# A change to a kernel

A Trainium2 kernel in raw Bass. Each change is traced through the code before it is run; then its result is given, and at the end why.

## The inputs

The reference program's inputs, by name, type and shape:

~~~text
x: float32 [4, 1024, 256]
ctx_1024: float32 [4, 77, 256]
mask_Bx1xSxS2_if1: int32 [4, 1, 1024, 77]
L0_attn_Wq: float32 [256, 256]
L0_attn_Wk: float32 [256, 256]
L0_attn_Wv: float32 [256, 256]
L0_attn_Wf1: float32 [256, 16]
L0_attn_Wf2: float32 [16, 256]
L0_attn_Wg: float32 [256, 16]
L0_attn_Wo1: float32 [256, 16]
L0_attn_Wo2: float32 [16, 256]
L0_attn_ln_w: float32 [256]
L0_attn_Wout: float32 [256, 256]
L0_xattn_Wq: float32 [256, 256]
L0_xattn_Wk: float32 [256, 256]
L0_xattn_Wv: float32 [256, 256]
L0_xattn_Wo: float32 [256, 256]
L0_xattn_bo: float32 [256]
L0_ffn_centroids: float32 [8, 256]
L0_ffn_routing_bias: float32 [8]
L0_ffn_Wfc_r: float32 [8, 1024, 256]
L0_ffn_Wproj_r: float32 [8, 256, 1024]
L0_ffn_Wfc_sh: float32 [2, 1024, 256]
L0_ffn_Wproj_sh: float32 [2, 256, 1024]
~~~

## The kernel

This version passes the check below. Parts that the changes do not touch are left out, as marked.

~~~python
from contextlib import ExitStack
import concourse.bass as bass
from concourse import mybir
F32 = mybir.dt.float32
I32 = mybir.dt.int32
ALU = mybir.AluOpType
ACT = mybir.ActivationFunctionType
AX = mybir.AxisListType
B, N, D = 4, 1024, 256
H, HD = 16, 16
SK = 77
NSH, NR, F = 2, 8, 1024
NE = NSH + NR
P = 128
KC = D // P
# ... lines 16 to 20 left out
CH = 2
NV = 2 * CH
NCH = 32
SB = CH * NCH
NSB = N // SB
R = P // SB
Q = P // NCH
# ... lines 28 to 37 left out
QK = 2
MAX_PASSES = W // P
LN_EPS = 1e-5
NORM_EPS = 1e-12
QSCALE = HD ** -0.5
MASKED = 1e30
MAX_ALL = 2 * W // P + NR - 1
REGION = MAX_ALL + 2
# ... lines 46 to 52 stand in the diff
LAY_KEPT = LAY + 2 * CH
KC_SLOTS = W_COL, K_COL, V_COL, E_COL, XK_COL = range(5)
EXPERTS = range(NE)
LATE = NE - 5
REST = NE - 2
# ... lines 58 to 60 left out
def decoder_layer(nc, x, xT, ctxT, mask, wkv, wqr, wf1, wf2, wg, wo1, wo2, ln_w, wout,
                  cqT, ckT, cvT, coT, cbo, centT, rbias, wfcT, wpT, out):
    with ExitStack() as ctx:
# ... lines 64 to 68 left out
        before, ones = sb("before", [P, P]), sb("ones", [P, P])
        head_mask = sb("head_mask", [P, 8])
        pair_mask = sb("pair_mask", [P, QK])
        neg_half, neg_one, ln_eps = sb("neg_half", [P, H]), sb("neg_one", [P, H]), sb("ln_eps", [P, B])
# ... lines 73 to 75 left out
        w_kv = sb("w_kv", [P, KC, 2 * D])
        w_q = sb("w_q", [P, KC, D])
        w_f1 = sb("w_f1", [P, KC, HD])
        low_rank = sb("low_rank", [4 * HD + 1, D])
        w_f2, w_o2, c_bo = low_rank[0:HD], low_rank[2 * HD:3 * HD], low_rank[4 * HD:4 * HD + 1]
        w_g = sb("w_g", [P, KC, H])
        w_o1 = sb("w_o1", [P, KC, HD])
        w_out = sb("w_out", [P, KC, D])
        lnw = sb("lnw", [P, KC])
        c_q = sb("c_q", [P, KC, D])
        c_o = sb("c_o", [P, KC, D])
        cent = sb("cent", [P, KC, 2, NR])
        r_bias = sb("r_bias", [1, B, 2, NR])
        keys = sb("keys", [P, KC, B, QK, SK])
        vals = sb("vals", [SK, B, H // 2, 3 * HD])
        pair_ones = sb("pair_ones", [SK, 3 * HD])
# ... lines 92 to 95 left out
        imask = sb("imask", [P, B, SK], I32)
        cap = sb("cap", [P, B, SK])
        probs = sb("probs", [P, B, H, SK])
        least = sb("least", [P, B, H])
        eT = sb("eT", [P, H, P])
# ... lines 101 to 134 left out
        xtp = sb("xtp", [P, KC, B, SB])
        xf1T = sb("xf1T", [HD, CH, P])
        graw = sb("graw", [P, CH, H])
        vec = sb("vec", [P, CH, 5, D])
        fbuf = sb("fbuf", [P, CH, D])
        qbuf = sb("qbuf", [P, CH, D])
        beta = sb("beta", [P, CH, H])
        zp = sb("zp", [P, CH, D])
        fk = vec[:, :, E_COL]
        tree = sb("tree", [P, CH, H, 8])
        hsum = sb("hsum", [P, 4, CH, H])
        dots = sb("dots", [P, 2, CH, H])
        coef = sb("coef", [P, CH, H, NV])
# ... lines 148 to 156 left out
        otm = sb("otm", [P, CH, H, 2, HV])
        ps = ctx.enter_context(nc.psum_tensor("ps", [P, 8, 512], F32))
        in_rows = [nc.dram_tensor(f"in_rows{i}", (REGION * P, D), F32, kind="Internal").ap() for i in range(2)]
        out_rows = [nc.dram_tensor(f"out_rows{i}", (REGION * P, D), F32, kind="Internal").ap() for i in range(2)]
        ACC, UP, STATE, A0, A1, PRE = 0, 2, 4, 5, 6, 7
        TURNED = UP, UP + 1, A0
        WEIGHED = A1, PRE
        KV = A0, A1
        LOW = {False: (PRE, ACC), True: (PRE, UP + 1)}
        QUERY = {False: ACC + 1, True: UP}
# ... lines 167 to 173 stand in the diff
         route, w_done, picked, pos_ps, bounds_done, bounds_seen_pe, bounds_seen_act, gx_ps, gx_sb, xo1_ps,
         xo1_sb, gate_ps, gate_sb, gated, wout_scaled, gT_ps, gT_sb, wout_ps, x_plus, sh_ps, sh_gelu,
# ... lines 176 to 182 stand in the diff
            gated wout_scaled gT_ps gT_sb wout_ps x_plus sh_ps sh_gelu expert_used0 expert_used1 acc_ps
            acc_sb warm rows_done scattered xg_in turn_ps xg_sb up_ps gelu_done y_ps y_sb y_stored
            y_complete gathered combined rows_zeroed""".split())
        expert_in, expert_used = (expert_in0, expert_in1), (expert_used0, expert_used1)
        ln_stats, ln_seen, ln_mv, ln_rstd, ln_out = ([sem(f"{what}{kind}") for kind in range(4)] for what in
# ... lines 188 to 202 left out
        def prep_before(sb_at):
            return sb_at and sb_at * PREP + max(sb_at - KEEP, 0) * (PREP_KEPT - PREP) - (PREP - PREP_FIRST)
# ... lines 205 to 218 left out
        def _(sp):
            def load_xt(sb_at):
                if later(sb_at):
                    sp.wait_ge(prep_b_ps, sb_at * CH)
                for c in range(KC):
                    sp.dma_start(xtp[:, c], xT_v[:, c, :, sb_at * SB:(sb_at + 1) * SB] if isinstance(sb_at, int)
                                 else xT_v[:, c, :, bass.ds(sb_at * SB, SB)]).then_inc(xt_in, 16)
            def load_expert(i):
                sp.dma_start(fc[:, i % 2], wfc_v[i]).then_inc(expert_in[i % 2], 16)
                sp.dma_start(pj[:, i % 2], wp_v[i]).then_inc(expert_in[i % 2], 16)
            def load_tile(m):
                sp.dma_start(xin[:, :, :], one(x, m).rearrange("m g b d -> g (m b) d")).then_inc(tile_in, 16)
                sp.dma_start(imask[:, :, :], one(mask, m).rearrange("m g b k -> g (m b) k")).then_inc(mask_in, 16)
            def next_tile(m):
                sp.wait_ge(ln_out[LN_1], m * B)
                sp.wait_ge(cap_done, m)
                load_tile(m)
            def next_expert(m, i):
                sp.wait_ge(expert_used[i % 2], m * (NE // 2) + (i // 2 + 1))
                load_expert((i + 2) % NE)
            def store_tile(m):
                sp.wait_ge(ln_out[LN_3], m * B + B)
                sp.dma_start(one(out, m).rearrange("m g b d -> g (m b) d"), y_out[:, :, :]).then_inc(out_stored, 16)
            def store_o(sb_at):
                sp.wait_ge(o_ready, sb_at - (KEEP - 1))
                for i in range(CH):
                    n = max(-(-(O_FIRST - sb_at * SB - i) // CH), 0)
                    at = sb_at % R * SB + i
                    for b in range(B):
                        sp.dma_start(o_rows[at + CH * n:at + CH * (NCH - 1) + 1:CH, b],
                                     otm[b * NCH + n:(b + 1) * NCH, i].rearrange("n h a v -> n (h a v)")).then_inc(o_stored, 16)
            def period(p, m=None, f=None, load=None, bound=False, ahead=R, stores=(None,) * R):
                def xt(j):
# ... lines 252 to 259 left out
                xt(0)
                if bound:
# ... lines 262 to 267 left out
                    xt(1)
# ... lines 269 to 285 left out
                xt(1)
# ... lines 287 to 289 left out
                    store_tile(f)
                for e in EXPERTS[1:4]:
                    used(m, e)
                outputs(1)
                used(m, 4)
# ... lines 295 to 301 stand in the diff
                sp.dma_start(hT[:, 0:KC, b * SK:(b + 1) * SK], chunked(ctxT[b])).then_inc(ctx_in, 16)
            sp.dma_start(hT[:, 2].rearrange("p (c n) -> p c n", c=KC), chunked(ckT)).then_inc(ctx_in, 16)
# ... lines 304 to 310 stand in the diff
            sp.dma_start(r_bias[:, :, 1], row(rbias).unsqueeze(1).to_broadcast([1, B, NR])).then_inc(xattn_w_in, 16)
            sp.dma_start(lnw[:, :], ln_w.rearrange("(c p) -> p c", p=P), allow_slow_non_contiguous=True).then_inc(xattn_w_in, 16)
            load_expert(0)
            load_expert(1)
            sp.wait_ge(pool_const, 1)
            for dst in (*in_rows, *out_rows):
                sp.dma_start(dst.rearrange("(p r) d -> p r d", p=P), o_rows[:, 0:1].to_broadcast([P, REGION, D])
# ... lines 318 to 327 left out
            sp.wait_ge(out_stored, 16 * TILES + 1)
        @block.tensor
        def _(pe):
            mm = nc.tensor.matmul
            def prepare(sb_at, acc_busy=False):
                at = sb_at * CH
                low, query = LOW[acc_busy], QUERY[acc_busy]
                xt = [[xtp[:, c].rearrange("p b (n i) -> p i b n", i=CH)[:, i] for c in range(KC)] for i in range(CH)]
                pe.wait_ge(xt_in, sb_at * (16 * KC) + 16 * KC)
                if later(at):
                    pe.wait_ge(kv_sb, at)
                for i in range(CH):
                    for c in range(KC):
                        mm(ps[0:HD, low[i], 0:P], w_f1[:, c], xt[i][c], start=c == 0, stop=c == KC - 1)
                    for c in range(KC):
                        ins = mm(ps[:, low[i], P:P + H], xt[i][c], w_g[:, c], start=c == 0, stop=c == KC - 1)
                    ins.then_inc(prep_a_ps, 1)
                for i in range(CH):
                    for c in range(KC):
                        mm(ps[:, KV[i], :], xt[i][c], w_kv[:, c], start=c == 0, stop=c == KC - 1)
                    if isinstance(sb_at, int) and sb_at >= KEEP:
                        for c in range(KC):
                            mm(ps[:, query, i * D:(i + 1) * D], xt[i][c], w_q[:, c], start=c == 0, stop=c == KC - 1)
# ... lines 351 to 356 stand in the diff
                        i = nc.tensor.transpose(ps[:, A0 + c, b * P:(b + 1) * P], src[:, b, c * P:(c + 1) * P], ident[:, :])
                    i.then_inc(done, 1)
            def gate_rows(n):
                pe.wait_ge(tile_in, n * 16 + (FIRST_BOUND * 16 + 16))
                turn(xin, gx_ps)
                pe.wait_ge(gx_sb, n * 2 + 2)
                for c in range(KC):
                    i = mm(ps[2 * HD:3 * HD, A0, :], w_o1[:, c], xtf[:, c], start=c == 0, stop=c == KC - 1)
                i.then_inc(xo1_ps, 1)
                pe.wait_ge(xo1_sb, n + 1)
                for b in range(B):
                    i = mm(ps[:, A0 + b // 2, (b % 2) * D:(b % 2 + 1) * D], xo1T[:, b * P:(b + 1) * P], w_o2,
                           start=True, stop=True)
                i.then_inc(gate_ps, 1)
            def project_rows(n):
# ... lines 372 to 374 left out
                for b in range(B):
                    for c in range(KC):
                        i = mm(ps[:, A0 + b // 2, (b % 2) * D:(b % 2 + 1) * D], xtf[:, c, b * P:(b + 1) * P],
                               w_out[:, c], start=c == 0, stop=c == KC - 1)
                i.then_inc(wout_ps, 1)
            def queries(m):
# ... lines 381 to 383 left out
                for half in range(KC):
                    for c in range(KC):
                        i = mm(ps[:, A0 + half, :], c_q[:, c, half * P:(half + 1) * P], xtf[:, c],
# ... lines 387 to 389 left out
            def scores(m):
                for b in range(B):
                    for two in range(2):
                        if b:
                            pe.wait_ge(sc_sb, m * (2 * B) + (2 * b + two - 1))
                        for half in range(2):
                            for j in range(2):
                                rows = slice(QK * HD * (2 * two + j), QK * HD * (2 * two + j + 1))
                                i = mm(ps[:, (UP, A0)[two] + j, half * QK * SK:(half + 1) * QK * SK],
                                       qT[rows, half, b * P:(b + 1) * P], keys[rows, half, b].rearrange("p h k -> p (h k)"),
                                       start=True, stop=True, tile_position=(rows.start, 0))
                        i.then_inc(sc_ps, 1)
            def turn_weights(m, b):
                pe.wait_ge(exp_done, m * B + (b + 1))
                for q in range(H // QH):
                    nth = b * (H // QH) + q
                    if nth >= len(TURNED):
                        pe.wait_ge(eT_sb, m * (4 * B) + (nth - len(TURNED) + 1))
                    for h in range(QH):
                        i = nc.tensor.transpose(ps[0:SK, TURNED[nth % len(TURNED)], h * P:(h + 1) * P], probs[:, b, q * QH + h], ident[:, :])
                    i.then_inc(eT_ps, 1)
            def weigh_values(m, b):
# ... lines 412 to 414 left out
                for odd in range(2):
                    for c in range(KC):
                        for pair, bank, done in ((vals[:, b], WEIGHED[c], attT_ps), (pair_ones[:, :].unsqueeze(1).to_broadcast([SK, H // 2, 3 * HD]), ACC + c, spread_ps)):
# ... lines 418 to 421 left out
                            if b == B - 1 and odd:
                                i.then_inc(done, 1)
# ... lines 424 to 455 left out
            def shared(m, e, between=lambda: None, late=lambda: None):
# ... lines 457 to 460 left out
                def up(g):
                    pe.wait_ge(sh_gelu, m * (2 * FG) + (e * FG + g + 1))
                    for c in range(KC):
                        ins = mm(ps[:, UP + g % 2, :], fc[:, par, c, g * P:(g + 1) * P], x2T[:, c],
                                 start=c == 0, stop=c == KC - 1)
                    ins.then_inc(sh_ps, 1)
                def down(g, behind=lambda: None):
                    pe.wait_ge(sh_gelu, m * (2 * FG) + (e * FG + g + 3))
                    for b in range(B):
                        if b % 2 == 0:
                            behind()
                        ins = mm(ps[:, ACC + b // 2, (b % 2) * D:(b % 2 + 1) * D], hT[:, g % 4, b * P:(b + 1) * P], pj[:, par, g],
# ... lines 473 to 480 left out
                for g in range(4, FG):
                    ins = down(g, late)
                ins.then_inc(expert_used[par], 1)
# ... lines 484 to 541 left out
            def period(p, m=None, f=None, bound=False, preps=Q, upcoming=None, begun=False, begin=False):
# ... lines 543 to 545 left out
                def banks_read(q):
                    done = p * Q + (min(q, preps - 1) + CH + 1)
                    pe.wait_ge(kv_sb, min(done, NSB * CH) if isinstance(p, int) else done)
# ... lines 549 to 597 left out
                if m is not None:
# ... lines 599 to 601 left out
                    for e in own:
                        if begin and e == own[-1]:
                            pe.wait_ge(route, m * ROUTE + ROUTE)
                            pe.wait_ge(acc_sb, m * 2 + 3)
                            prepare((p + 1) * R + 1)
                        routed(m, e, *bounds_of[e])
                if m == LAST:
# ... lines 609 to 616 stand in the diff
                    i = mm(ps[:, UP + half, 0:B * SK], hT[:, 2, c * D + half * P:c * D + (half + 1) * P], hT[:, c, 0:B * SK],
                           start=c == 0, stop=c == KC - 1)
                i.then_inc(ctx_k_ps, 1)
            pe.wait_ge(kv_sb, CH)
            for b in range(B):
                for c in range(KC):
# ... lines 623 to 630 stand in the diff
                period(p, p, p - 1)
            period(4, 4, 3, begin=True)
            period(5, None, 4, upcoming=5, begun=True)
            period(6, 5, bound=True, upcoming=6, begin=True)
            period(7, 6, 5, bound=True, preps=CH, upcoming=7, begun=True)
            period(8, 7, 6, bound=True, preps=0)
        @block.scalar
        def _(act):
            fn = nc.scalar.activation
            def prepare(sb_at, acc_busy=False):
                at = sb_at * CH
                low, query = LOW[acc_busy], QUERY[acc_busy]
                for i in range(CH):
                    act.wait_ge(prep_a_ps, at + i + 1)
                    fn(xf1T[:, i], ps[0:HD, low[i], 0:P], ACT.Copy).then_inc(xf1_sb, 1)
                    fn(graw[:, i], ps[:, low[i], P:P + H], ACT.Copy).then_inc(xf1_sb, 1)
                act.wait_ge(xf1_sb, at * 2 + 2 * CH)
                if later(sb_at):
                    act.wait_ge(block_laid, laid_before(sb_at))
                fn(beta[:, :, :], graw[:, :, :], ACT.Sigmoid).then_inc(fq_sb, 1)
                for i in range(CH):
                    act.wait_ge(prep_b_ps, at + i + 1)
                    fn(fbuf[:, i], ps[:, low[i], D:2 * D], ACT.Sigmoid).then_inc(fq_sb, 1)
                if isinstance(sb_at, int) and sb_at >= KEEP:
# ... lines 655 to 660 stand in the diff
                    fn(dst[:, c], ps[:, A0 + c, :], ACT.Copy, scale=scale).then_inc(done, 1)
            def gate_rows(n):
                out_of_banks(xtf, gx_ps, gx_sb, n)
                act.wait_ge(xo1_ps, n + 1)
                fn(xo1T, ps[2 * HD:3 * HD, A0, :], ACT.Copy).then_inc(xo1_sb, 1)
                act.wait_ge(gate_ps, n + 1)
                fn(halves(gate[:, :, :]), ps[:, A0:A0 + 2, :], ACT.Sigmoid).then_inc(gate_sb, 1)
# ... lines 668 to 672 left out
            def scores(m):
                for b in range(B):
                    for two in range(2):
                        act.wait_ge(sc_ps, m * (2 * B) + (2 * b + two + 1))
                        first = (UP, A0)[two]
                        for half in range(2):
                            i = fn(probs[:, b, half * 8 + 4 * two:half * 8 + 4 * two + 4].rearrange("g (j q) k -> g j (q k)", j=2),
                                   ps[:, first:first + 2, half * QK * SK:(half + 1) * QK * SK], ACT.Copy)
                        i.then_inc(sc_sb, 1)
            def exponentials(m, b):
                if m in SHIFTED:
                    act.wait_ge(shifted, SHIFTED.index(m) * B + (b + 1))
                    fn(probs[:, b], probs[:, b], ACT.Exp, scale=-1.0).then_inc(exp_done, 1)
                    return
                act.wait_ge(min_done, m * B + (b + 1))
                for h in range(H):
                    i = fn(probs[:, b, h], probs[:, b, h], ACT.Exp, bias=least[:, b, h:h + 1], scale=-1.0)
                i.then_inc(exp_done, 1)
            def turn_weights(m, b):
                for q in range(H // QH):
                    nth = b * (H // QH) + q
                    act.wait_ge(eT_ps, m * (4 * B) + (nth + 1))
                    fn(eT[0:SK, q * QH:(q + 1) * QH].rearrange("k h g -> k (h g)"), ps[0:SK, TURNED[nth % len(TURNED)], :], ACT.Copy
                       ).then_inc(eT_sb, 1)
            def inverse_sums(m):
                for c in range(KC):
                    act.wait_ge(spread_ps, m * 2 + (c + 1))
                    fn(xtf[:, c], ps[:, ACC + c, :], ACT.Ln).then_inc(logged, 1)
                for c in range(KC):
                    act.wait_ge(logged, m * 2 + (c + 1))
                    fn(xtf[:, c], xtf[:, c], ACT.Exp, scale=-1.0).then_inc(spread_sb, 1)
            def router(m, between):
# ... lines 705 to 707 left out
                fn(rt[:, :, :].rearrange("g b e -> g (b e)"), ps[:, A0, 0:B * 2 * NR], ACT.Sigmoid).then_inc(rt_sb, 1)
            def weights(m):
                act.wait_ge(route, m * ROUTE + 14)
                fn(w_tok[:, m % 2, 0], rone[:, 4], ACT.Sigmoid).then_inc(w_done, 1)
                fn(w_tok[:, m % 2, 1], rone[:, 4], ACT.Sigmoid, scale=-1.0).then_inc(w_done, 1)
            def shared(m, e, between=lambda: None):
                for g in range(FG):
                    act.wait_ge(sh_ps, m * (2 * FG) + (e * FG + g + 1))
                    fn(hT[:, g % 4], ps[:, UP + g % 2, :], ACT.Gelu).then_inc(sh_gelu, 1)
# ... lines 717 to 726 left out
            def rows_turned(m, n):
                act.wait_ge(turn_ps, n)
                fn(xg[:, :, :].rearrange("p c n -> p (c n)"), ps[:, UP, 0:KC * P], ACT.Copy).then_inc(xg_sb, 1)
# ... lines 730 to 748 left out
            def routed(m, e, base, lo, hi):
                fn(tiny[:, :], tiny[:, :], ACT.Gelu).then_inc(warm, 1)
                with act.If(lo < hi), act.Fori(lo, hi) as n:
# ... lines 752 to 761 left out
                    fn(y[:, :], ps[:, UP + 1, 0:D], ACT.Copy).then_inc(y_sb, 1)
                    act.wait_ge(y_sb, n + 2)
                    act.dma_start(out_rows[m % 2][bass.ds(at * P, P)], y[:, :]).then_inc(y_stored, 16)
            def sums(m):
                act.wait_ge(acc_ps, m + 1)
                act.wait_ge(out_stored, m * 16 + 1)
                for a in range(2):
                    fn(halves(y_out[:, :, :])[:, a], ps[:, ACC + a, :], ACT.Copy).then_inc(acc_sb, 1)
# ... lines 770 to 777 left out
            def period(p, m=None, f=None, bound=False, preps=Q, upcoming=None, begun=False, begin=False):
                def prep(q):
                    if q < preps:
                        prepare(p * R + (q // CH + 1), bound and q > 0)
# ... lines 782 to 817 left out
                if m is not None:
                    own = EXPERTS[NSH:NE if m == LAST else REST if bound else LATE]
                    ahead = [None] * (len(own) - 1) + [lambda: prepare((p + 1) * R + 1)]
                    hi = routed_experts(m, own, ahead if begin else ())
                return hi
            act.sem_inc(sh_gelu, 2)
# ... lines 824 to 832 stand in the diff
            for p in range(1, FIRST_BOUND - 1):
                period(p, p, p - 1)
            period(4, 4, 3, begin=True)
            period(5, None, 4, upcoming=5, begun=True)
            period(6, 5, bound=True, upcoming=6, begin=True)
# ... lines 838 to 840 left out
        def _(pool):
# ... lines 842 to 864 left out
            def combine(m, part):
                wide = lambda a: a.unsqueeze(2).to_broadcast([P, B, D])
# ... lines 867 to 877 left out
            def centre(kind, m, src, dst):
                pool.wait_ge(ln_mv[kind], m * B + B)
                tt(dst[:, :], src[:, :], ln_of[kind][0][:, :, 0].unsqueeze(2).to_broadcast([P, B, D]), ALU.subtract).then_inc(ln_out[kind], B // 2)
            def scale(kind, m, dst):
                pool.wait_ge(ln_rstd[kind], m * 2 + 2)
                pool.wait_ge(ln_out[kind], m * B + B // 2)
                tt(dst[:, :], dst[:, :], ln_of[kind][1][:, :].unsqueeze(2).to_broadcast([P, B, D]), ALU.mult).then_inc(ln_out[kind], B // 2)
            def normalize(kind, m, src, dst):
# ... lines 886 to 893 left out
            def cap_scores(m, b):
                pool.wait_ge(cap_done, m + 1)
                pool.wait_ge(sc_sb, m * (2 * B) + (2 * b + 2))
                tt(probs[:, b], probs[:, b], cap[:, b].unsqueeze(1).to_broadcast([P, H, SK]), ALU.add).then_inc(capped, 1)
            def shift_scores(m, b):
                pool.wait_ge(min_done, m * B + (b + 1))
                tt(probs[:, b], probs[:, b], least[:, b].unsqueeze(2).to_broadcast([P, H, SK]), ALU.subtract).then_inc(shifted, 1)
            heads = lambda a: a.rearrange("p c (h d) -> p c h d", h=H)
            by_head = lambda a: a.unsqueeze(3).to_broadcast([P, a.shape[1], H, HD])
            def preparations(sb_at):
# ... lines 904 to 910 left out
                def k_square():
                    pool.wait_ge(kv_sb, sb_at * CH + CH)
# ... lines 913 to 954 left out
            def prepare(sb_at, i, op):
                if i:
                    pool.wait_ge(prep_pool, prep_before(sb_at) + i)
                op().then_inc(prep_pool, 1)
            def steps(sb_at, keep, following=True, jobs=(), late=False):
# ... lines 960 to 979 left out
                for c in range(NCH):
# ... lines 981 to 985 left out
                    if c >= first:
                        n, left = c - first, last - first
                        for i, op in ops[n * len(ops) // left:(n + 1) * len(ops) // left]:
                            prepare(sb_at + 1, i, op)
            consts = 0
            def const(ins):
                nonlocal consts
                consts += 1
                ins.then_inc(pool_set, 1)
            def ordered():
                pool.wait_ge(pool_set, consts)
            memset, select = nc.gpsimd.memset, nc.gpsimd.affine_select
            for dst, value in ((ident[:, :], 0.0), (twice[:, :], 0.0), (before[:, :], 1.0), (ones[:, :], 1.0), (head_mask[:, :], 1.0),
                               (lower[:, :, :], 1.0), (neg_half[:, :], -0.5), (neg_one[:, :], -1.0), (ln_eps[:, :], LN_EPS),
                               (o_rows[:, :, :], 0.0), (r_bias[:, :, 0], 0.0), (chosen[:, B], 0.0), (tiny[:, :], 0.0), (osum[:, :, :, :], 0.0), (coef[:, :, :, :], 0.0)):
                const(memset(dst, value))
            for dst, step, n, base in ((index8[:, :], 1, NR, -NR), (pass_at[:, :], P, MAX_PASSES, 0)):
                const(nc.gpsimd.iota(dst, pattern=[[step, n]], base=base, channel_multiplier=0,
# ... lines 1004 to 1012 left out
                         pattern=[[1, NR + 1], [-1, NR]], channel_multiplier=0))
            const(select(out=head_mask[:, :], in_=head_mask[:, :], compare_op=ALU.is_ge, fill=0.0, base=0, pattern=[[-HD, 8]],
                         channel_multiplier=1))
            ordered()
# ... lines 1017 to 1024 stand in the diff
                if bound:
                    jobs.append((at[LN_GATE], lambda: rsqrt(LN_GATE, m - FIRST_BOUND)))
                if m is not None:
                    if bound:
                        jobs += [(at[LN_1], lambda: rsqrt(LN_1, m)), (at[LN_2], lambda: rsqrt(LN_2, m))]
# ... lines 1030 to 1034 left out
                if f is not None:
                    jobs += [(at["gather"] + (i if bound or not keep else 2 * i), lambda i=i: gather(f, i)) for i in range(MOVES)]
                    jobs += [(at["combine"] + 2 * i, lambda i=i: combine(f, i)) for i in range(WEIGHTED)]
                    jobs += [(at[LN_3] + 1, lambda: rsqrt(LN_3, f)), (at[LN_3] + 2, lambda: centre(LN_3, f, y_out, y_out)),
                             (at[LN_3] + 4, lambda: scale(LN_3, f, y_out))]
# ... lines 1040 to 1068 left out
        def _(dve):
# ... lines 1070 to 1073 left out
            def layer_norm(t, at, kind, n, src, dst, ready=None):
                mv, rstd = ln_of[kind]
                if t == at:
                    if ready is not None:
                        dve.wait_ge(*ready)
                    for b in range(B):
                        nc.vector.bn_stats(stats[:, b], src[:, b]).then_inc(ln_stats[kind], 1)
# ... lines 1081 to 1089 left out
            def add_banks(t, at, dst, ready, done):
                for a in due(t, at, 2, 2):
                    dve.wait_ge(*ready)
                    tt(halves(dst)[:, a], ps[:, A0 + a, :], halves(dst)[:, a], ALU.add).then_inc(done, 1)
# ... lines 1094 to 1104 left out
            def minima(t, m, at):
                for b in range(B):
                    if t == at[b]:
                        if m >= FIRST_BOUND:
                            dve.wait_ge(cap_done, m + 1)
                            dve.wait_ge(sc_sb, m * (2 * B) + (2 * b + 2))
                            tt(probs[:, b], probs[:, b], cap[:, b].unsqueeze(1).to_broadcast([P, H, SK]), ALU.add).then_inc(capped, 1)
# ... lines 1112 to 1118 left out
            def routing(m, part):
# ... lines 1120 to 1125 left out
                def then(ins):
                    nonlocal n
                    n += 1
                    ins.then_inc(route, 1)
                def after():
                    dve.wait_ge(route, m * ROUTE + n)
# ... lines 1132 to 1154 left out
                if part == 4:
# ... lines 1156 to 1159 left out
                    then(tt(rbuf[:, 7], rbuf[:, 7], raw_s, ALU.mult))
                    after()
                    then(red(rone[:, 4], rbuf[:, 7], AX.X, ALU.add))
                if part == 5:
                    dve.wait_ge(pos_ps, m + 1)
                    total = count_ps[:, B * NR:B * NR + NR].unsqueeze(2).to_broadcast([P, NR, MAX_PASSES])
                    then(tt(over[:, :, :], total, pass_at[:, :].unsqueeze(1).to_broadcast([P, NR, MAX_PASSES]), ALU.is_gt))
                    after()
                    then(red(passes[:, :], over[:, :, :], AX.X, ALU.add))
                    after()
                    then(tt(lterm[:, :, :], lower[:, :, :], passes[:, :].unsqueeze(1).to_broadcast([P, NR + 1, NR]), ALU.mult))
                    after()
                    then(red(first_pass[:, :], lterm[:, :, :], AX.X, ALU.add))
                    after()
                    then(ts(first_row[:, :], first_pass[:, 0:NR], float(P), None, ALU.mult))
                    then(tt(edges[:, :], first_pass[0:1, :], pass_base[:, :].to_broadcast([1, NR + 1]), ALU.add))
                    after()
                    then(tt(rbuf[:, 0], count_ps[:, 0:B * NR].rearrange("g (b e) -> g b e", b=B),
                            first_row[:, :].unsqueeze(1).to_broadcast([P, B, NR]), ALU.add))
                    copy(bounds[:, :], edges[:, :]).then_inc(bounds_done, 1)
                    then(copy(pass_base[:, :], edges[:, NR:NR + 1]))
                if part == 6:
                    after()
                    then(tt(place[:, 0], first_hot, rbuf[:, 0], ALU.mult))
                    then(tt(place[:, 1], second_hot, rbuf[:, 0], ALU.mult))
                    after()
                    then(red(row_of[:, :, :], place[:, :, :, :], AX.X, ALU.add))
                    after()
                    copy(rows[:, m % 2], row_of[:, :, :]).then_inc(rows_done, 1)
                assert n == ROUTE_PARTS[part + 1]
            def attention_after(t, m, bound, at):
# ... lines 1191 to 1204 left out
                for part, lag in enumerate(ROUTE_LAGS):
# ... lines 1206 to 1209 left out
                    dve.wait_ge(combined, m * WEIGHTED + WEIGHTED)
                    layer_norm(0, 0, LN_3, m, y_out[:, :, :], None)
            def first_preparation():
                heads = lambda a: a.rearrange("p c (h d) -> p c h d", h=H)
# ... lines 1214 to 1220 stand in the diff
                    done += 1
                def after():
                    dve.wait_ge(prep_pool, done)
                def sums(dst):
                    after()
                    then(red(dst, heads(zp[:, :]), AX.X, ALU.add))
                def weighted(col, kind):
                    after()
                    then(tt(heads(zp[:, :]), vec[:, 1, col].rearrange("p (h d) -> p h d", h=H).unsqueeze(1).to_broadcast([P, CH, H, HD]),
# ... lines 1230 to 1241 stand in the diff
                then(tt(zp[:, :], fk[:, :], k, ALU.mult))
                then(tt(heads(w), heads(fk[:, :]), by_head(hsum[:, 3]), ALU.mult))
                sums(hsum[:, 2])
                then(tt(vec[:, 1, XK_COL], vec[:, 1, K_COL], fbuf[:, 0], ALU.mult))
                after()
                then(tt(hsum[:, 2], hsum[:, 2], hsum[:, 3], ALU.mult))
                after()
                then(tt(heads(zp[:, :]), heads(k), by_head(hsum[:, 2]), ALU.mult))
                after()
                then(tt(zp[:, :], zp[:, :], fk[:, :], ALU.add))
                after()
                then(tt(heads(e), heads(zp[:, :]), by_head(hsum[:, 3]), ALU.mult))
                for kind, col in enumerate((K_COL, E_COL)):
                    after()
                    then(tt(zp[:, :], z, by_step(vec[:, 1, col]), ALU.mult))
                    sums(dots[:, kind])
                then(tt(z, z, by_step(fbuf[:, 1]), ALU.mult))
                weighted(W_COL, 0)
# ... lines 1260 to 1265 stand in the diff
                def across(dst, src):
                    wide = src.unsqueeze(3).to_broadcast([P, src.shape[1], H, 2])
                    nc.vector.transpose(dst.rearrange("p n d -> p d n"), wide).then_inc(block_laid, 1)
                def by_d(src):
                    return src.rearrange("p (h d) -> p d h", h=H)
                dve.wait_ge(prep_pool, prep_before(sb_at + 1))
                for i in range(CH):
                    nc.vector.transpose(vrec[:, :, i].rearrange("p n v -> p v n"), vec[:, i, V_COL].rearrange("p (g v) -> p v g", v=HV)).then_inc(block_laid, 1)
                across(rec_g[:, :, :], by_d(fbuf[:, CH - 1]))
                for i in range(CH):
                    for kind in range(2):
                        across(rec_in[:, :, 2 * i + kind], by_d(vec[:, i, (XK_COL, E_COL)[kind]]))
                for i in range(CH):
                    for kind in range(2):
                        across(rec_out[:, :, :, 2 * i + kind], by_d(vec[:, i, (W_COL, K_COL)[kind]]))
# ... lines 1281 to 1286 left out
            def output_terms(sb_at, c, state):
                if pair_of(sb_at, c) > 1:
                    dve.wait_ge(o_sums, pair_of(sb_at, c) - 1)
                tt(oprod[:, c % (2 * PAIR)], state.unsqueeze(1).to_broadcast([P, CH, HV, EH]),
                   rec_q[:, c].unsqueeze(2).to_broadcast([P, CH, HV, EH]), ALU.mult).then_inc(o_terms, 1)
            def steps(sb_at, keep, after=lambda t: None):
                base = sb_at * (NCH * STEP) + 2
                dve.wait_ge(block_laid, laid_before(sb_at + 1))
                def place_v(c):
                    red(prod[:, :, :, :, HD].rearrange("p r (i k) v -> p k (r i) v", k=2)[:, 1],
                        vrec[:, c:c + PLACED].rearrange("p r i v -> p (r i) v").unsqueeze(3), AX.X, ALU.add).then_inc(v_placed, 1)
                place_v(0)
                for c in range(NCH):
                    at = base + c * STEP
                    old, new = (c - 1) % RING, c % RING
                    for h in range(2):
                        cols = slice(h * HC, (h + 1) * HC)
                        dve.wait_ge(step_done, at + (h - 1))
                        tt(prod[:, c % PLACED, :, cols, 0:HD],
                           SE[:, old, cols, 0:HD].unsqueeze(1).to_broadcast([P, NV, HC, HD]),
                           rec_in[:, c].unsqueeze(2).to_broadcast([P, NV, HC, HD]), ALU.mult).then_inc(step_done, 1)
# ... lines 1308 to 1314 left out
                    tt(terms[:, :, :, NV], SE[:, old, :, 0:HD],
                       rec_g[:, c].unsqueeze(1).to_broadcast([P, HV, HD]), ALU.mult).then_inc(decayed, 1)
                    for h in range(2):
                        cols = slice(h * HC, (h + 1) * HC)
                        dve.wait_ge(step_done, at + (3 + h))
                        tt(terms[:, cols, :, 0:NV],
                           SE[:, old, cols, HD:EH].unsqueeze(2).to_broadcast([P, HC, HD, NV]),
                           rec_out[:, c].unsqueeze(1).to_broadcast([P, HC, HD, NV]), ALU.mult).then_inc(step_done, 1)
# ... lines 1323 to 1333 left out
                    for i in range(CH):
                        after(c * CH + i)
            def last_outputs(sb_at):
# ... lines 1337 to 1339 left out
                for i in range(CH):
                    ins = nc.vector.transpose(otm[:, i].rearrange("p h a v -> p v (h a)"), osum[:, :, i].rearrange("p n v -> p v n"))
                ins.then_inc(o_ready, 1)
            def period(p, m=None, f=None, bound=False, keep=False):
                at = FREE_AT if not bound else BOUND_AT if f is None else LATER_AT
                def after(t):
                    if m is not None:
                        attention_after(t, m, bound, at)
                    if f is not None:
                        last_stats(t, f, at[LN_3])
                for j in range(R):
                    sb_at = p * R + j
                    kept = keep and sb_at >= KEEP
                    steps(sb_at, kept, lambda t: after(j * SB + t))
# ... lines 1354 to 1358 left out
                nc.vector.memset(SE[:, RING - 1, h * HC:(h + 1) * HC, 0:HD], 0.0).then_inc(step_done, 1)
            nc.vector.memset(prod[:, :, :, :, HD:HD + 2], 0.0).then_inc(dve_const, 1)
            nc.vector.memset(vals[:, :, :, :], 0.0).then_inc(dve_const, 1)
            nc.vector.memset(pass_base[:, :], 0.0).then_inc(dve_const, 1)
            for i in range(3):
# ... lines 1364 to 1381 stand in the diff
            for p in range(1, FIRST_BOUND - 1):
                period(p, p, p - 1)
            period(4, 4, 3)
            period(5, None, 4, keep=True)
            period(6, 5, bound=True, keep=True)
# ... lines 1387 to 1396 left out
def kernel(x, ctx_1024, mask_Bx1xSxS2_if1, L0_attn_Wq, L0_attn_Wk, L0_attn_Wv, L0_attn_Wf1, L0_attn_Wf2, L0_attn_Wg,
# ... lines 1398 to 1407 left out
    arrays = dict(
        x=tiled(x), xT=t(x), ctxT=t(ctx_1024), mask=tiled(mask),
        wkv=np.concatenate([np.asarray(L0_attn_Wk), np.asarray(L0_attn_Wv)], 1), wqr=L0_attn_Wq, wf1=L0_attn_Wf1,
        wf2=L0_attn_Wf2, wg=L0_attn_Wg, wo1=L0_attn_Wo1, wo2=L0_attn_Wo2, ln_w=L0_attn_ln_w, wout=L0_attn_Wout,
        cqT=t(L0_xattn_Wq), ckT=t(L0_xattn_Wk), cvT=t(L0_xattn_Wv), coT=t(L0_xattn_Wo), cbo=L0_xattn_bo,
        centT=t(L0_ffn_centroids), rbias=L0_ffn_routing_bias,
# ... lines 1414 to 1423 left out
~~~

## The check

Each version is built for the chip and then run in the instruction-level simulator with its race detector on. The run must end, and the outputs must be finite and agree with the reference within bounds. A version can fail by a data race, a semaphore race, a deadlock, NaN or inf, wrong values, a read of memory that it has not written, or a refusal by the build. The simulator fills memory that was never written with NaN and refuses most reads of bytes that still belong to an earlier tile.

## Change 1, to the kernel above

~~~diff
--- before.py
+++ after.py
@@ -46,7 +46,7 @@
 MOVES = 2 * B
 WEIGHTED = 4
 PREP, PREP_KEPT = 42, 58
-PREP_NORMS, PREP_FIRST = 10, 33
+PREP_FIRST = 27
 PREP_FROM, PREP_FROM_KEPT, PREP_FROM_SECOND, PREP_DONE_KEPT = 13, 5, 4, 29
 PREP_FROM_LATE, PREP_DONE_LATE = 10, 31
 LAY = CH + 2 * NV + 1
@@ -167,7 +167,7 @@
         SE = ps[:, STATE, 0:RING * HV * EH].rearrange("p (r v e) -> p r v e", r=RING, v=HV)
         count_ps = ps[:, PRE, P + H + H:P + H + H + (B + 1) * NR]
         (attn_w_in, xattn_w_in, ctx_in, xt_in, expert_in0, expert_in1, tile_in, mask_in, o_stored, out_stored,
-         pool_set, pool_const, dve_const, ctx_k_ps, ctx_v_ps, ctx_done, prep_a_ps, prep_b_ps, xf1_sb, fq_sb,
+         pool_set, pool_const, dve_const, ctx_k_ps, ctx_v_ps, ctx_done, first_ps, first_k, first_root, prep_a_ps, prep_b_ps, xf1_sb, fq_sb,
          kv_sb, sum_seen, prep_pool, block_laid, v_placed, step_done, decayed, o_terms, o_tree, o_sums, o_ready,
          cap_done, x1T_ps, x1T_sb, q_ps, q_sb, sc_ps, sc_sb, capped, min_done, shifted, exp_done, eT_ps,
          eT_sb, attT_ps, spread_ps, logged, spread_sb, attT_sb, wo_ps, resid, x2T_ps, doubled, x2T_sb, rt_ps, rt_sb,
@@ -176,7 +176,7 @@
          expert_used0, expert_used1, acc_ps, acc_sb, warm, rows_done, scattered, xg_in, turn_ps, xg_sb, up_ps,
          gelu_done, y_ps, y_sb, y_stored, y_complete, gathered, combined, rows_zeroed) = map(sem, """
             attn_w_in xattn_w_in ctx_in xt_in expert_in0 expert_in1 tile_in mask_in o_stored out_stored
-            pool_set pool_const dve_const ctx_k_ps ctx_v_ps ctx_done prep_a_ps prep_b_ps xf1_sb fq_sb kv_sb
+            pool_set pool_const dve_const ctx_k_ps ctx_v_ps ctx_done first_ps first_k first_root prep_a_ps prep_b_ps xf1_sb fq_sb kv_sb
             sum_seen prep_pool block_laid v_placed step_done decayed o_terms o_tree o_sums o_ready cap_done x1T_ps x1T_sb q_ps q_sb sc_ps sc_sb capped min_done shifted exp_done eT_ps eT_sb
             attT_ps spread_ps logged spread_sb attT_sb wo_ps resid x2T_ps doubled x2T_sb rt_ps rt_sb route w_done picked
             pos_ps bounds_done bounds_seen_pe bounds_seen_act gx_ps gx_sb xo1_ps xo1_sb gate_ps gate_sb
@@ -295,7 +295,7 @@
             sp.sem_inc(o_stored, 1)
             sp.sem_inc(out_stored, 1)
             load_xt(0)
-            for dst, src in ((w_f1, wf1), (w_g, wg), (w_kv, wkv), (w_q, wqr)):
+            for dst, src in ((w_kv, wkv), (w_f1, wf1), (w_g, wg)):
                 sp.dma_start(dst[:, :, :], chunked(src)).then_inc(attn_w_in, 16)
             sp.dma_start(w_f2, wf2).then_inc(attn_w_in, 16)
             for b in range(B):
@@ -304,7 +304,7 @@
             sp.dma_start(hT[:, 3].rearrange("p (c n) -> p c n", c=KC), chunked(cvT)).then_inc(ctx_in, 16)
             load_xt(1)
             load_tile(0)
-            for dst, src in ((c_q[:, :, :], cqT), (c_o[:, :, :], coT), (cent[:, :, 0], centT), (cent[:, :, 1], centT), (w_o1[:, :, :], wo1), (w_out[:, :, :], wout)):
+            for dst, src in ((c_q[:, :, :], cqT), (c_o[:, :, :], coT), (cent[:, :, 0], centT), (cent[:, :, 1], centT), (w_o1[:, :, :], wo1), (w_out[:, :, :], wout), (w_q[:, :, :], wqr)):
                 sp.dma_start(dst, chunked(src)).then_inc(xattn_w_in, 16)
             sp.dma_start(w_o2, wo2).then_inc(xattn_w_in, 16)
             sp.dma_start(c_bo, row(cbo)).then_inc(xattn_w_in, 16)
@@ -351,6 +351,27 @@
                 for i in range(CH):
                     pe.wait_ge(xf1_sb, (at + i) * 2 + 2)
                     mm(ps[:, low[i], D:2 * D], xf1T[:, i], w_f2, start=True, stop=True).then_inc(prep_b_ps, 1)
+            def prepare_first():
+                low = LOW[False]
+                xt = [[xtp[:, c].rearrange("p b (n i) -> p i b n", i=CH)[:, i] for c in range(KC)] for i in range(CH)]
+                def keys_or_values(half):
+                    for i in range(CH):
+                        for c in range(KC):
+                            ins = mm(ps[:, KV[half], i * D:(i + 1) * D], xt[i][c], w_kv[:, c, half * D:(half + 1) * D],
+                                     start=c == 0, stop=c == KC - 1)
+                    ins.then_inc(first_ps, 1)
+                pe.wait_ge(xt_in, 16 * KC)
+                for i in range(CH):
+                    for c in range(KC):
+                        mm(ps[0:HD, low[i], 0:P], w_f1[:, c], xt[i][c], start=c == 0, stop=c == KC - 1)
+                    for c in range(KC):
+                        ins = mm(ps[:, low[i], P:P + H], xt[i][c], w_g[:, c], start=c == 0, stop=c == KC - 1)
+                    ins.then_inc(prep_a_ps, 1)
+                keys_or_values(0)
+                for i in range(CH):
+                    pe.wait_ge(xf1_sb, i * 2 + 2)
+                    mm(ps[:, low[i], D:2 * D], xf1T[:, i], w_f2, start=True, stop=True).then_inc(prep_b_ps, 1)
+                keys_or_values(1)
             def turn(src, done):
                 for c in range(KC):
                     for b in range(B):
@@ -609,8 +630,8 @@
                     drained(m, bounds_of[NE - 1][1])
             pe.sem_inc(y_ps, 1)
             pe.wait_ge(pool_const, 1)
-            pe.wait_ge(attn_w_in, 5 * 16)
-            prepare(0)
+            pe.wait_ge(attn_w_in, 4 * 16)
+            prepare_first()
             pe.wait_ge(ctx_in, 6 * 16)
             for half in range(KC):
                 for c in range(KC):
@@ -623,8 +644,8 @@
                     i = mm(ps[0:SK, ACC + b // 2, (b % 2) * D:(b % 2 + 1) * D], hT[:, c, b * SK:(b + 1) * SK],
                            hT[:, 3, c * D:(c + 1) * D], start=c == 0, stop=c == KC - 1)
                 i.then_inc(ctx_v_ps, 1)
-            pe.wait_ge(xattn_w_in, 10 * 16)
-            pe.wait_ge(ctx_done, KC + 2 * B)
+            pe.wait_ge(xattn_w_in, 11 * 16)
+            pe.wait_ge(ctx_done, KC * QK + 2 * B)
             period(0, 0)
             pe.wait_ge(wout_scaled, KC)
             for p in range(1, FIRST_BOUND - 1):
@@ -655,6 +676,36 @@
                     fn(qbuf[:, :, :].rearrange("p i d -> p (i d)"), ps[:, query, 0:CH * D], ACT.Silu).then_inc(fq_sb, 1)
                 for i in range(CH):
                     fn(vec[:, i, K_COL:V_COL + 1].rearrange("p c d -> p (c d)"), ps[:, KV[i], :], ACT.Silu).then_inc(kv_sb, 1)
+            def prepare_first():
+                low, k, v = LOW[False], vec[:, :, K_COL], vec[:, :, V_COL]
+                for i in range(CH):
+                    act.wait_ge(prep_a_ps, i + 1)
+                    fn(xf1T[:, i], ps[0:HD, low[i], 0:P], ACT.Copy).then_inc(xf1_sb, 1)
+                    fn(graw[:, i], ps[:, low[i], P:P + H], ACT.Copy).then_inc(xf1_sb, 1)
+                act.wait_ge(first_ps, 1)
+                fn(k, ps[:, KV[0], :].rearrange("p (i d) -> p i d", i=CH), ACT.Silu).then_inc(first_k, 1)
+                act.wait_ge(prep_pool, 3)
+                fn(hsum[:, 1], hsum[:, 0], ACT.Sqrt).then_inc(first_root, 1)
+                act.wait_ge(xf1_sb, 2 * CH)
+                fn(beta[:, :, :], graw[:, :, :], ACT.Sigmoid).then_inc(fq_sb, 1)
+                for i in range(CH):
+                    act.wait_ge(prep_b_ps, i + 1)
+                    fn(fbuf[:, i], ps[:, low[i], D:2 * D], ACT.Sigmoid).then_inc(fq_sb, 1)
+                act.wait_ge(first_ps, 2)
+                fn(v, ps[:, KV[1], :].rearrange("p (i d) -> p i d", i=CH), ACT.Silu).then_inc(kv_sb, CH)
+            def context():
+                act.wait_ge(dve_const, 7)
+                for c in range(KC):
+                    act.wait_ge(ctx_k_ps, c + 1)
+                    for j in range(QK):
+                        fn(keys[:, c, :, j], ps[:, UP + c, 0:B * SK].rearrange("p (b k) -> p b k", b=B), ACT.Copy,
+                           scale=pair_mask[:, j:j + 1]).then_inc(ctx_done, 1)
+                for b in range(B):
+                    act.wait_ge(ctx_v_ps, b // 2 * 2 + 2)
+                    for odd in range(2):
+                        fn(vals[:, b, :, 2 * odd * HD:(2 * odd + 1) * HD],
+                           ps[0:SK, ACC + b // 2, (b % 2) * D:(b % 2 + 1) * D].rearrange("k (h o d) -> k o h d", o=2, d=HD)[:, odd],
+                           ACT.Copy).then_inc(ctx_done, 1)
             def out_of_banks(dst, ready, done, m, scale=1.0):
                 for c in range(KC):
                     act.wait_ge(ready, m * 2 + (c + 1))
@@ -824,9 +875,10 @@
             act.sem_inc(acc_sb, 1)
             act.sem_inc(y_sb, 1)
             act.sem_inc(y_stored, 1)
-            prepare(0)
+            prepare_first()
+            context()
             act.wait_ge(pool_const, 1)
-            act.wait_ge(xattn_w_in, 10 * 16)
+            act.wait_ge(xattn_w_in, 11 * 16)
             for c in range(KC):
                 fn(w_out[:, c], w_out[:, c], ACT.Copy, scale=lnw[:, c:c + 1]).then_inc(wout_scaled, 1)
             period(0, 0)
@@ -1017,8 +1069,6 @@
             select(out=head_mask[:, :], in_=head_mask[:, :], compare_op=ALU.is_ge, fill=0.0, base=HD - 1, pattern=[[HD, 8]],
                    channel_multiplier=-1).then_inc(pool_const, 1)
             pool.wait_ge(pool_set, consts)
-            for i, op in enumerate(preparations(0)[:PREP_NORMS]):
-                prepare(0, i, op)
             def period(p, m=None, f=None, bound=False, keep=False):
                 at = FREE_AT if not bound else BOUND_AT if f is None else LATER_AT
                 jobs = []
@@ -1214,7 +1264,7 @@
                 by_head = lambda a: a.unsqueeze(3).to_broadcast([P, a.shape[1], H, HD])
                 by_step = lambda a: a.unsqueeze(1).to_broadcast([P, CH, D])
                 k, w, e, z = vec[:, :, K_COL], vec[:, :, W_COL], vec[:, :, E_COL], vec[:, 0, W_COL:K_COL + 1]
-                done = PREP_NORMS
+                done = 0
                 def then(ins):
                     nonlocal done
                     ins.then_inc(prep_pool, 1)
@@ -1230,12 +1280,19 @@
                             by_head(dots[:, kind]), ALU.mult))
                     after()
                     then(tt(z, z, zp[:, :], ALU.add))
+                dve.wait_ge(first_k, 1)
+                then(tt(zp[:, :], k, k, ALU.mult))
+                sums(hsum[:, 0])
                 after()
-                dve.wait_ge(fq_sb, CH + 1)
+                then(nc.vector.tensor_scalar(hsum[:, 0], hsum[:, 0], NORM_EPS * NORM_EPS, None, ALU.max))
+                dve.wait_ge(first_root, 1)
+                then(nc.vector.reciprocal(hsum[:, 1], hsum[:, 1]))
+                after()
                 then(tt(heads(vec[:, 0:1, XK_COL]), heads(vec[:, 0:1, K_COL]), by_head(hsum[:, 1, 0:1]), ALU.mult))
-                then(tt(hsum[:, 3], beta[:, :], neg_one[:, :].unsqueeze(1).to_broadcast([P, CH, H]), ALU.mult))
                 after()
                 then(tt(heads(k), heads(k), by_head(hsum[:, 1]), ALU.mult))
+                dve.wait_ge(fq_sb, CH + 1)
+                then(tt(hsum[:, 3], beta[:, :], neg_one[:, :].unsqueeze(1).to_broadcast([P, CH, H]), ALU.mult))
                 after()
                 then(tt(fk[:, :], fbuf[:, :], k, ALU.mult))
                 after()
@@ -1260,6 +1317,7 @@
                 weighted(K_COL, 1)
                 then(tt(vec[:, 1, E_COL], vec[:, 1, E_COL], fbuf[:, 0], ALU.mult))
                 then(tt(fbuf[:, 1], fbuf[:, 1], fbuf[:, 0], ALU.mult))
+                dve.wait_ge(kv_sb, CH)
                 assert done == PREP_FIRST, done
             def lay_out(sb_at):
                 kept = isinstance(sb_at, int) and sb_at >= KEEP
@@ -1364,18 +1422,6 @@
                 nc.vector.memset(pair_ones[:, i * HD:(i + 1) * HD], float(i != 1)).then_inc(dve_const, 1)
             dve.wait_ge(pool_const, 1)
             red(pair_mask[:, :], head_mask[:, :].rearrange("p (g j) -> p j g", j=QK), AX.X, ALU.add).then_inc(dve_const, 1)
-            dve.wait_ge(dve_const, 7)
-            for c in range(KC):
-                dve.wait_ge(ctx_k_ps, c + 1)
-                tt(keys[:, c], ps[:, UP + c, 0:B * SK].rearrange("p (b k) -> p b k", b=B).unsqueeze(2).to_broadcast([P, B, QK, SK]),
-                   pair_mask[:, :].unsqueeze(1).unsqueeze(3).to_broadcast([P, B, QK, SK]), ALU.mult).then_inc(ctx_done, 1)
-            for b in range(B):
-                dve.wait_ge(ctx_v_ps, b // 2 * 2 + 2)
-                for odd in range(2):
-                    nc.vector.tensor_copy(
-                        vals[:, b, :, 2 * odd * HD:(2 * odd + 1) * HD],
-                        ps[0:SK, ACC + b // 2, (b % 2) * D:(b % 2 + 1) * D].rearrange("k (h o d) -> k o h d", o=2, d=HD)[:, odd]
-                    ).then_inc(ctx_done, 1)
             first_preparation()
             lay_out(0)
             period(0, 0)
~~~

### Trace

1. Hunks, in order.
- Constants: `PREP_NORMS` goes; `PREP_FIRST` becomes 27, from 33.
- Semaphore lists: `first_ps`, `first_k`, `first_root` added in the tuple and in the name string, both after `ctx_done`.
- SP start: `attn_w_in` loads are now w_kv, w_f1, w_g, then w_f2; w_q moves to the `xattn_w_in` list.
- PE: new `prepare_first`, touching banks PRE (7), ACC (0), A0 (5), A1 (6), SBUF `xtp`, semaphores `first_ps`, `prep_a_ps`, `prep_b_ps`.
- PE start: waits become 4*16, 11*16 and `KC * QK + 2 * B`.
- ACT: new `prepare_first` and `context`, touching `vec`, `hsum`, `beta`, `fbuf`, `keys`, `vals`.
- ACT start calls both, and its `xattn_w_in` wait becomes 11*16.
- Pool: its ten preparation operations for block 0 are removed.
- DVE: `first_preparation` does the norm itself, gains `wait_ge(kv_sb, CH)`, and the context copies are removed together with `wait_ge(dve_const, 7)`.

2. Names and load counts. Each list gains the same three names in the same place, so the `map` still pairs them. `attn_w_in` receives three loads plus w_f2, which is 4, so 64 is the full count. `xattn_w_in`: seven chunked loads (c_q, c_o, cent twice, w_o1, w_out, w_q), then w_o2, c_bo, r_bias, lnw: 11. The printed reader of w_q is `prepare` for `sb_at >= KEEP`, behind PE's 11*16 wait. Counts agree.

3. `ctx_done`. `context` increments once per (c, j), 2*2 = 4, and once per (b, odd), 8. The total is 12, and `KC * QK + 2 * B` = 12.

The operands: `ps[:, UP + c, 0:308]` as [P, 4, 77] into `keys[:, c, :, j]` [P, 4, 77], with a [P, 1] scale, a form already used with `lnw[:, c:c + 1]`. ScalarE may read PSUM and write SBUF. `pair_mask` is the seventh `dve_const` increment (prod, vals, pass_base, three pair_ones, then the mask), and ACT waits for 7, which also covers the zeroing of `vals`.

4. Wait removed from DVE: `dve_const, 7`. Are the earlier memsets of `prod` and `pass_base` still ordered before DVE's own use? The `after()` waits in `first_preparation` wait on later DVE instructions, and the queue is strict FIFO. `pair_ones` and `vals` reach PE through ACT's wait for 7 followed by `ctx_done`. Nothing is lost.

5. Count of `prep_pool`. New start: square 1, sum 2, max 3, reciprocal 4, XK 5, k scaled 6, hsum 3 is 7, fk 8. The old code stood at 10 + XK 11, hsum 12, k 13, fk 14. The difference is 6, and 33 - 6 = 27. `prep_before(1)` with no kept block is 42 - (42 - 27) = 27, so `lay_out(0)` waits on 27, which is reached.

6. The norm across DVE and ACT. DVE waits `first_k` 1, squares, sums, takes the max, count 3. ACT waits `prep_pool` 3, takes Sqrt of `hsum[:, 0]` into `hsum[:, 1]`, increments `first_root`; DVE waits for that and inverts in place. ACT's `first_k` precedes its wait, and PE's `first_ps` 1 needs nothing later from ACT. No cycle. `neg_one` is covered by DVE's `pool_const` wait, which follows Pool's `ordered()`. `beta` and `fbuf` are covered by `fq_sb` 3 (one plus two). `V_COL` is covered by `kv_sb` 2 before `lay_out(0)`.

7. PSUM in `prepare_first`. A0 takes K for i = 0 in columns 0:256 and i = 1 in 256:512; the second start clears bits, not data, after the first group has ended. A1 does the same for V. ACT reads A0 after `first_ps` 1 and A1 after 2. PE writes PRE and ACC columns D:2D only after `xf1_sb` 2 and 4, that is, after ACT's reads. The later context values in ACC wait `kv_sb` CH, behind ACT's read of bank ACC. Banks hold.

8. SBUF operand `xtp`. It is one buffer, `[P, KC, B, SB]`, not doubled. Who refills it, and on what signal? SP runs `load_xt(0)`, weights, context loads, then `load_xt(1)`, which does:
`if later(sb_at): sp.wait_ge(prep_b_ps, sb_at * CH)`, then DMAs into `xtp[:, c]`.
For `sb_at` = 1 the threshold is 2. The definition of `later` is left out; if it were false for 1, the load would have no wait at all, which is weaker still.

9. Does `prep_b_ps` = 2 still mean that PE has finished with `xtp`? In `prepare`, the order is: w_f1 and w_g matmuls on xt, then the `KV[i]` matmuls on xt, then the query ones, and last the `xf1T` by `w_f2` matmuls carrying `prep_b_ps`. All xt reads stand before the signal.

In `prepare_first` the order is: w_f1 and w_g on xt, `keys_or_values(0)` on xt, the two `xf1T` matmuls with `.then_inc(prep_b_ps, 1)`, and then `keys_or_values(1)`. That last call issues, for i = 0, 1 and c = 0, 1, `mm(ps[:, KV[half], i * D:(i + 1) * D], xt[i][c], ...)`, four matmuls that load `xtp` as the stationary operand after the signal has reached 2.

10. Is there some other order between those four reads and the DMA? SP's path between `load_xt(0)` and `load_xt(1)` shows only DMA issues, no waits, and a wait ahead of them could not depend on these reads unless it named `first_ps` 2 or `kv_sb` 2. `first_ps` is waited on by ACT alone. The Trainium skill's DMA page says that a semaphore wait takes place on the issuing sequencer before dispatch, so once `prep_b_ps` is 2 SP is free to issue. PE waits on nothing of SP's there either. So the DMA write of `xtp[:, 0]` and `xtp[:, 1]` and the value matmuls' reads of the same bytes are unordered. If the DMA landed early, V of block 0 would be computed from block 1's rows.

11. Remaining places. `xf1T` is rewritten by ACT only in `prepare(1)`, after `prep_a_ps` 3, which PE issues after these matmuls. Pool's own later increments of `prep_pool` depend on hidden operations; the printed `k_square` waits on `kv_sb`, 4 for block 1, which comes after ACT's block-1 work. No further fault appears there.

12. Weighing. Counts, banks and the DVE–ACT handshake close. The moved value matmuls do not: the refill of `xtp` is released by `prep_b_ps` while four reads of it still lie ahead. That missing order exists on every schedule, so the race detector is expected to report SP's DMA write of `xtp` against PE's read. Wrong values are possible only if timing lets the write win, so they rank below it.

Verdict before the run: it fails with a data race (chance of passing: 4 in 100).

### Result

The version failed with a data race.

~~~text
RaceCondition: Single-core race (core 0)
WRITE(xtp) without proper synchronization with prior op READ(xtp) which is PE instruction #15, but this WRITE is only synchronized with PE instructions through #14. The current op is SDMA packets on HWDGE queue of SP (qSPDynamicHW) engines 0,1,2,3,4,5,6,7,8,9,10,11,12,13,14,15 (#12 on engine 0).
Prior Instruction I-488 :  PE Matmult out=[dt.float32@ps_set+3072:[[4096, 128], [1, 256]]] in=[dt.float32@w_kv_set+256:[[1024, 128], [1, 256]], dt.float32@xtp_set:[[512, 128], [2, 128]]] start_tensor_calc=True stop_tensor_calc=False tile_size=(128, 128) tile_position=(0, 0) 
Current Instruction I-67 :  SP DMACopy wait:S[prep_b_ps]>=2 out=[dt.float32@xtp_set:[[512, 128], [64, 4], [1, 64]]] in=[dt.float32@in_xT_set+64:[[1024, 128], [262144, 4], [1, 64]]] queue=qSPDynamicHW mode=Copy oob_is_err=True cce_op=AluOpType.bypass single_packet=False ant_dge_precooked=True  update:S[xt_in]+=16
~~~

## Trying a fix

Steps 9 and 10 found this. PE instruction #15 (I-488), reading `w_kv` from column 256, opens `keys_or_values(1)`; SP's refill I-67 waits only for `prep_b_ps` 2, which covers #14. SP needs `first_ps` 2, which leaves PE's new order untouched.

~~~diff
--- before.py
+++ after.py
@@ -303,4 +303,5 @@
             sp.dma_start(hT[:, 2].rearrange("p (c n) -> p c n", c=KC), chunked(ckT)).then_inc(ctx_in, 16)
             sp.dma_start(hT[:, 3].rearrange("p (c n) -> p c n", c=KC), chunked(cvT)).then_inc(ctx_in, 16)
+            sp.wait_ge(first_ps, 2)
             load_xt(1)
             load_tile(0)
~~~

`first_ps` reaches 2 on the last value matmul, so both refills of `xtp` follow all its reads for block 0. PE's inputs up to there are issued by SP before the new wait, so no cycle forms, and no third increment of `first_ps` exists. Later refills keep `prep_b_ps`, whose order in `prepare` is sound. What remains is a fault behind the first one, perhaps in the moved context copies or in left-out waits on `prep_pool`. Chance of passing: 84 in 100.

The patched version passed the check.

The pass confirms that `first_ps` at 2 orders the refill of `xtp` behind block 0's last value matmul, though the patched version was not run on a chip. The patch cures the fault. It holds `load_xt(1)` until those four matmuls have ended, as it must, and with it every later SP load, whose overlap with them is given up. Calling `keys_or_values(1)` ahead of the `w_f2` loop would mend it too, at the price of part of PE's new order.

## Why change 1 failed

A refill must be ordered behind every read of the buffer it overwrites, not only behind those issued before some signal. The rule comes from the race detector and from the Trainium skill's architecture overview, which calls unsynchronized concurrent access to the same memory a real hazard. Before the change, `prepare` issued all its reads of `xtp` ahead of the signal.

A chip could compute block 0's values from block 1's columns; whether the DMA would land early enough was not tried on one.

The trace in hindsight. The forecast was right. Steps 8 to 10 decided it: one `xtp` buffer, a release that comes before four value matmuls, and no other wait on SP between the loads. Step 10 is wrong that only a wait on `first_ps` 2 or `kv_sb` 2 could depend on these reads: `ctx_k_ps`, which PE increments after these matmuls, would do so too. SP has no wait there at all, so the verdict stands. Step 11 leaned on left-out Pool operations, and step 8 on the unseen `later`; the wait printed in the message shows that it was issued. The patched version adds one SP wait and passed, which settles the counts, the DVE–ACT handshake and the banks for the check.

To carry over. When reads of a buffer are moved behind an instruction whose semaphore also releases a later write of that buffer, list every read of that buffer still issued after the increment, and check which other wait covers those reads.
